# A change to a kernel

A Trainium2 kernel in raw Bass. Each change is traced through the code before it is run; then its result is given, and at the end why.

## The inputs

From the reference program:

~~~python
kernel_name = 'mk_flamingo_gated_d2_seqx_r8_927d6c'
~~~

The reference program's inputs, by name, type and shape:

~~~text
x: float32 [2, 512, 128]
ctx_1024: float32 [2, 154, 128]
g_xattn: float32 [2]
g_ffn: float32 [2]
L0_xattn_Wq: float32 [128, 1024]
L0_xattn_Wk: float32 [128, 1024]
L0_xattn_Wv: float32 [128, 1024]
L0_xattn_Wo: float32 [1024, 128]
L0_xattn_bo: float32 [128]
L0_xattn_q_gamma: float32 [64]
L0_xattn_q_beta: float32 [64]
L0_xattn_k_gamma: float32 [64]
L0_xattn_k_beta: float32 [64]
L0_ffn_w_router: float32 [8, 128]
L0_ffn_w_gate: float32 [256, 128]
L0_ffn_w_down: float32 [8, 128, 256]
L1_xattn_fm_w: float32 [8, 8]
L1_xattn_fm_b: float32 [8]
L1_xattn_fc_w: float32 [128, 256]
L1_xattn_fc_b: float32 [128]
L1_ffn_Wr: float32 [128, 8]
L1_ffn_br: float32 [8]
L1_ffn_W1: float32 [8, 128, 512]
L1_ffn_b1: float32 [8, 512]
L1_ffn_W2: float32 [8, 512, 128]
L1_ffn_b2: float32 [8, 128]
~~~

## The kernel

This version passes the check below. Parts that the changes do not touch are left out, as marked.

~~~python
from contextlib import ExitStack
import numpy as np
import concourse.bass as bass
from concourse import mybir
ALU = mybir.AluOpType
ACT = mybir.ActivationFunctionType
AX = mybir.AxisListType
F32 = mybir.dt.float32
F16 = mybir.dt.float16
BF16 = mybir.dt.bfloat16
U32 = mybir.dt.uint32
P = 128
B, N, D = 2, 512, 128
M = 154
KA, KC, KCP = 128, 26, 32
KW = KA + KCP
TB = N // P
T = B * TB
NH, HD = 16, 64
G = 4
NG = NH // G
GT = B * NG
EPS = 1e-5
# ... lines 24 to 26 left out
FD = 16
R1 = 32
NB = (N * B + E1 * (P - 1)) // P
WS = 64.0
ROWW = 2 * D + 1
ROW = {}
# ... lines 33 to 37 left out
ROWS = _at
def build(nc, x_d, out_d, rows_d, ident_d, tri_d, ctx_d, wq_d, wk_d, wv_d, wo_d, cols_d, fmq_d, unused_d,
          wgate_d, wdown_d, wrouter_d, fcw_d, wr_d, w1_d, b1_d, w2_d, b2_d):
    with ExitStack() as ctx:
        def sb(name, shape, dt=F32):
            return ctx.enter_context(nc.sbuf_tensor(name, shape, dt))
        def sem(name):
            return ctx.enter_context(nc.semaphore(name))
# ... lines 46 to 64 left out
        def row(name):
            a, b = ROW[name]
            return rows[:, a:b]
# ... lines 68 to 89 left out
        mx0 = sb("mx0", [P, 2, TB, R1], F16)
        mx0T = sb("mx0T", [P, 2, N // G], F16)
        ones16 = sb("ones16", [P, R1], F16)
        onesblk = sb("onesblk", [P, P], F16)
# ... lines 94 to 158 left out
        xs_d = nc.dram_tensor("sorted_tokens", (NB * P, ROWW), F32, kind="Internal").ap()
        ps = ctx.enter_context(nc.psum_tensor("ps", [P, 8, 512], F32))
# ... lines 161 to 238 left out
        s_proj = sem("projection_in_psum")
        s_sqr = sem("squares")
        s_ss = sem("square_sums")
        s_ry = sem("head_rsqrt")
        s_km = sem("keys_normalised")
        s_km2 = sem("keys_doubled")
        s_vh = sem("values_hi")
        s_vl = sem("values_lo")
        s_kt = sem("keys_transposed")
        s_kf = sem("keys_f32")
        s_kh = sem("keys_hi")
        s_kl = sem("keys_lo")
        s_qn = sem("queries_normalised")
        s_qh = sem("queries_hi")
        s_ql = sem("queries_lo")
        s_ones = sem("constant_columns")
        s_vz0 = sem("value_tables_set")
        s_mz = sem("maxima_table_zeroed")
        s_fin = sem("out_stored")
        s_qt = sem("queries_transposed")
        s_qea = sem("queries_out_act")
        s_qed = sem("queries_out_dve")
        s_s1 = sem("scores_for_max")
        s_mx = sem("maxima")
        s_mt = sem("maxima_transposed")
        s_md = sem("maxima_in_stacks")
        s_s2 = sem("scores")
        s_e = sem("exps")
        s_eh = sem("exps_hi")
        s_el = sem("exps_lo")
        s_pv = sem("weighted_values")
        s_st = sem("sums_transposed")
        s_o0 = sem("heads_normalised")
        s_wo = sem("attention_projected")
        s_mv = sem("ln_statistics")
        s_bo = sem("bias_added")
        s_x = sem("residual_updated")
        JOBS = (("kv", 0), ("kv", 1), ("q", 0), ("q", 1), ("q", 2), ("q", 3), ("kv", 2), ("kv", 3),
                ("q", 4), ("q", 5), ("q", 6), ("q", 7))
        NJ = len(JOBS)
        KTJOB = (3, 4, 5, 6, 9, 10, 11, 12)
        PROJ = []
        for _n in range(NJ):
            kind, i = JOBS[_n]
            PROJ.append(("k" if kind == "kv" else "q", i))
            if _n and JOBS[_n - 1][0] == "kv":
                PROJ.append(("km", JOBS[_n - 1][1]))
            if kind == "kv":
                PROJ.append(("v", i))
        def tail_values(part, b, j):
            lo = R1 * j
            return vcb0[lo:lo + KC, part, NG * b:NG * b + NG, :, lo:lo + R1]
        def tail_of(pv, j):
            return pv.rearrange("p (g j) (a d) -> p g j a d", j=G, a=2)[R1 * j:R1 * j + KC, :, j]
        def job_of(what, i):
            return JOBS.index(("q" if what == "q" else "kv", i))
        def pair(n):
            b = 2 * (n % 3)
            return ps[:, b:b + 2, :]
        def pair_of(what, i):
            return pair(PROJ.index((what, i)))
        q_stack = qs.rearrange("p t h a d -> p t h (a d)")
        def busy(pe, bank, n):
            for _ in range(n):
                pe.matmul(ps[:, bank, :], ident16[:], ident16[:].unsqueeze(1).to_broadcast([P, N // P, P]), start=True, stop=True)
        def groups():
            return range(-2, GT + 1)
        def where(g, j):
            return G * g + j, g // NG, G * (g % NG) + j
        def q_bank(g, half):
            return 4 if g == 0 and half else 5
        SLOTS = (0, 1, 2, G, 3)
        SL = len(SLOTS)
        def s_bank(n):
            return 2 + n % 2
        def attention_pe(pe):
            def scores_for_max(g, j):
                i, b, h = where(g, j)
                if j == 0:
                    pe.wait_ge(s_qed, g + 1)
                if j == 2:
                    pe.wait_ge(s_qea, g + 1)
                for half in range(2):
                    if i:
                        pe.wait_ge(s_mx, 2 * (i - 1) + half + 1)
                    for u in range(2):
                        t = 2 * half + u
                        last = pe.matmul(ps[:, half, u * M:u * M + M], qT[:, g % 3, j, t * P:t * P + P],
                                         kT[:, 0, b, h, 0:M], start=True, stop=True)
                    last.then_inc(s_s1, 1)
            def scores(g, n):
                slot = SLOTS[n]
                n += SL * g
                if slot == 0:
                    pe.wait_ge(s_md, 64 * (g + 1))
                if n >= 2:
                    pe.wait_ge(s_eh, n - 1)
                for w in range(2):
                    if slot < G:
                        i, b, h = where(g, slot)
                        last = pe.matmul(ps[:, s_bank(n), :], kT[:, w, b, h, 0:KA], qT[:, g % 3, slot, :],
                                         start=(w == 0), stop=(w == 1))
                    else:
                        for j in range(G):
                            i, b, h = where(g, j)
                            last = pe.matmul(ps[KCP * j:KCP * j + KCP, s_bank(n), :], kT[:, w, b, h, KA:KW],
                                             qT[:, g % 3, j, :], start=(w == 0), stop=(w == 1),
                                             tile_position=(0, KCP * j))
                last.then_inc(s_s2, 1)
            def queries_in(g, half):
                if g % NG == 0 and half == 0:
                    pe.wait_ge(s_ql, TB * (g // NG + 1))
                    pe.wait_ge(s_kl, NG * (g // NG + 1))
                if g and half:
                    pe.wait_ge(s_qed, g + 1)
                elif g:
                    pe.wait_ge(s_qea, g)
                o = ps[:, q_bank(g, half), :].bitcast(F16)
                for u in range(2):
                    h = G * (g % NG) + 2 * half + u
                    for t in range(TB):
                        last = pe.transpose(o[:, u * N + t * P:u * N + t * P + P],
                                            q_stack[:, TB * (g // NG) + t, h, :], ident16[:])
                last.then_inc(s_qt, 1)
            def summed(g):
                pe.wait_ge(s_el, SL * (g + 1))
                if g:
                    pe.wait_ge(s_st, g)
                for part, e in enumerate((eh, el)):
                    for j in range(G):
                        pe.matmul(ps[R1 * j:R1 * j + R1, 4, :], ones16[:], e[:, g % 2, j, :], start=(part == 0), stop=False,
                                  tile_position=(0, R1 * j))
                for part, e in enumerate((eh, el)):
                    last = pe.matmul(ps[:, 4, :], onesblk[:], e[:, g % 2, G, :], start=False, stop=(part == 1))
                last.then_inc(s_pv, 1)
            def times_values(g, half):
                b = g // NG
                if g:
                    pe.wait_ge(s_o0, 2 * (g - 1) + half + 1)
                for n, (e, v) in enumerate(((eh, 0), (eh, 1), (el, 0))):
                    for j in range(G):
                        h = G * (g % NG) + j
                        pe.matmul(ps[R1 * j:R1 * j + R1, 6 + half, :], va[:, v, b, h, R1 * half:R1 * half + R1],
                                  e[:, g % 2, j, :], start=(n == 0), stop=False, tile_position=(0, R1 * j))
                for n, (e, v) in enumerate(((eh, 0), (eh, 1), (el, 0))):
                    last = pe.matmul(ps[:, 6 + half, :], vcb0[:, v, g, half, :], e[:, g % 2, G, :],
                                     start=False, stop=(n == 2))
                last.then_inc(s_pv, 1)
            def projected(t, out, groups):
                for g in groups:
                    for half in range(2):
                        last = pe.matmul(out, o0[:, g, half, (t % TB) * P:(t % TB + 1) * P],
                                         wo[:, (2 * (g % NG) + half) * P:(2 * (g % NG) + half + 1) * P],
                                         start=(g % NG == 0 and half == 0), stop=(g % NG == NG - 1 and half == 1))
                return last
            for it in groups():
                ahead, now, behind = 0 <= it + 1 < GT, 0 <= it < GT, 0 <= it - 1 < GT
                if it == 0:
                    pe.wait_ge(s_qn, 2 * T)
                    pe.wait_ge(s_mt, 1)
                    busy(pe, 2, 8)
                if now:
                    scores(it, 0)
                if ahead:
                    scores_for_max(it + 1, 1)
                if now:
                    scores(it, 1)
                if ahead:
                    scores_for_max(it + 1, 2)
                if now:
                    scores(it, 2)
                if ahead:
                    scores_for_max(it + 1, 3)
                if behind:
                    summed(it - 1)
                    times_values(it - 1, 0)
                if now:
                    scores(it, 3)
                if it + 2 < GT:
                    queries_in(it + 2, 0)
                if behind:
                    times_values(it - 1, 1)
                if now:
                    scores(it, 4)
                if it + 2 < GT:
                    scores_for_max(it + 2, 0)
                    queries_in(it + 2, 1)
                if it in (GT - 2, GT - 1):
                    pe.wait_ge(s_qea, GT)
                    pe.wait_ge(s_qed, GT)
                    pe.wait_ge(s_o0, 2 * NG)
                    pe.wait_ge(dma["wo"], 16)
                    for t in range(2 * (it - GT + 2), 2 * (it - GT + 2) + 2):
                        projected(t, ps[:, 5, t * P:t * P + P], range(NG)).then_inc(s_wo, 1)
            pe.wait_ge(s_mx, 2 * G * GT)
            pe.wait_ge(s_eh, SL * GT)
            pe.wait_ge(s_o0, 2 * GT - 2)
            for t in range(TB, T):
                projected(t, ps[:, t - TB, 0:D], range(NG, GT - 1))
            pe.wait_ge(s_o0, 2 * GT)
            for t in range(TB, T):
                projected(t, ps[:, t - TB, 0:D], (GT - 1,)).then_inc(s_wo, 1)
        def queries_out(eng, g, half):
            o = ps[:, q_bank(g, half), :].bitcast(F16).rearrange("p (u n) -> p u n", u=2)
            dst = qT[:, g % 3, 2 * half:2 * half + 2, :]
            eng.wait_ge(s_qt, 2 * g + half + 1)
            if half == 1:
                eng.activation(dst, o, ACT.Copy).then_inc(s_qea, 1)
            else:
                eng.tensor_copy(dst, o).then_inc(s_qed, 1)
        def maxima_to_stacks(sp, g):
            sp.wait_ge(s_mt, g + 1)
            for q in range(P // R1):
                sp.dma_start(qT[P - 1:P, g % 3, :, :].rearrange("p j (t q n) -> p (j t) q n", t=TB, q=P // R1)[:, :, q, :],
                             mx0T[R1 * q:R1 * q + G, g % 2, :].rearrange("p (t n) -> p t n", n=R1)).then_inc(s_md, 16)
        def attention_act(act):
            for it in groups():
                if it == 0:
                    act.wait_ge(s_kl, GT)
                for n in range(SL):
                    if not 0 <= it < GT:
                        continue
                    slot, i = SLOTS[n], SL * it + n
                    act.wait_ge(s_s2, i + 1)
                    if it:
                        act.wait_ge(s_el, i - SL + 1)
                    act.activation(e32[:, slot, :], ps[:, s_bank(i), :], ACT.Exp).then_inc(s_e, 1)
                    if it >= 2:
                        act.wait_ge(s_pv, 3 * (it - 1))
                    act.activation(eh[:, it % 2, slot, :], ps[:, s_bank(i), :], ACT.Exp).then_inc(s_eh, 1)
                if it + 2 < GT:
                    queries_out(act, it + 2, 1)
        def attention_pool(pool, beside):
            for g in range(GT):
                for n, slot in enumerate(SLOTS):
                    pool.wait_ge(s_eh, SL * g + n + 1)
                    if g >= 2:
                        pool.wait_ge(s_pv, 3 * (g - 1))
                    pool.tensor_tensor(el[:, g % 2, slot, :], e32[:, slot, :], eh[:, g % 2, slot, :],
                                       ALU.subtract).then_inc(s_el, 1)
                beside(g)
        def attention_dve(dve, link, midway):
            def maxima(g, heads):
                for j in heads:
                    i = G * g + j
                    if j == 0 and g >= 2:
                        dve.wait_ge(s_mt, g - 1)
                    for half in range(2):
                        dve.wait_ge(s_s1, 2 * i + half + 1)
                        dve.tensor_reduce(mx0[:, g % 2, 2 * half:2 * half + 2, j],
                                          ps[:, half, 0:2 * M].rearrange("p (u m) -> p u m", u=2),
                                          AX.X, ALU.max).then_inc(s_mx, 1)
            def maxima_transposed(g):
                dve.wait_ge(s_mx, 2 * G * (g + 1))
                if g >= 2:
                    dve.wait_ge(s_md, 64 * (g - 1))
                dve.transpose(mx0T[:, g % 2, :], mx0[:, g % 2].rearrange("p t r -> p (t r)")).then_inc(s_mt, 1)
            def weighted(g):
                dve.wait_ge(s_pv, 3 * g + 1)
                if g:
                    dve.wait_ge(s_o0, 2 * g)
                dve.transpose(s0T.rearrange("p i r -> p (i r)"), ps[:, 4, :]).then_inc(s_st, 1)
                dve.wait_ge(s_st, g + 1)
                link(dve.reciprocal(rs0[:], s0T[:, :, 0]))
                link(dve.transpose(s0R, rs0[:].unsqueeze(2).to_broadcast([P, N // R1, R1])))
                for half in range(2):
                    if half and g + 3 < GT:
                        queries_out(dve, g + 3, 0)
                    dve.wait_ge(s_pv, 3 * g + half + 2)
                    dve.tensor_tensor(o0[:, g, half, :], ps[:, 6 + half, :], s0R, ALU.mult).then_inc(s_o0, 1)
            dve.wait_ge(s_mz, 1)
            for it in groups():
                if 0 <= it + 1 < GT:
                    maxima(it + 1, range(1, G))
                    maxima_transposed(it + 1)
                if 0 <= it - 1 < GT:
                    weighted(it - 1)
                if it + 2 < GT:
                    if it < 1:
                        queries_out(dve, it + 2, 0)
                    maxima(it + 2, (0,))
                if it == GT - 1:
                    midway()
        def z_bank(g):
            return 5 if g == 1 else 4
        def max_bank(n, u):
            return u if n in (0, 2, 4, 6) else 6 + u
        def max_bank_read(n, u):
            return 2 * (n - (2 if n < 2 * TB else 1)) + u + 1
        def query_features(pe, g):
            if g == 0:
                pe.wait_ge(s_xf, 5)
                pe.wait_ge(dma["fcw"], 16)
            if g == NG:
                pe.wait_ge(s_xf, 6)
            if g == 2:
                pe.wait_ge(s_fq, 1)
            if g >= 3:
                pe.wait_ge(s_ebc, g - 2)
            pe.matmul(ps[:, z_bank(g), :], fmq[:, g % NG].rearrange("p j r -> p (j r)"),
                      xnT[:, N * (g // NG):N * (g // NG) + N], start=True, stop=True).then_inc(s_zq, 1)
        def features_pe(pe):
            def scores_for_max(g, t):
                if t == 0:
                    pe.wait_ge(s_fq, g + 1)
                    if g == 0:
                        pe.wait_ge(s_yw, 2 * T - 2)
                for u in range(2):
                    if g or t >= 2:
                        pe.wait_ge(s_mxb, max_bank_read(TB * g + t, u))
                    lo, hi = 2 * R1 * u, 2 * R1 * u + 2 * R1
                    pe.matmul(ps[:, max_bank(TB * g + t, u), 0:2 * M], qT1[lo:hi, g, t * P:t * P + P], kb[lo:hi, g, 2 * u:2 * u + 2, 0:M],
                              start=True, stop=True, tile_position=(lo, 0)).then_inc(s_s1b, 1)
            def scores(g):
                pe.wait_ge(s_mdb[g % 2], 64 * (g // 2 + 1))
                if g == 0:
                    pe.wait_ge(s_mxb, 2 * 6 + 2)
                    pe.wait_ge(s_yw, 2 * T)
                for j in range(G):
                    if g:
                        pe.wait_ge(s_eb, G * (g - 1) + j + 1)
                    lo, hi = R1 * j, R1 * j + R1
                    pe.matmul(ps[:, j, :], kb[lo:hi, g, j, 0:KA], qT1[lo:hi, g, :], start=True, stop=True,
                              tile_position=(lo, 0)).then_inc(s_sb, 1)
            def scores_c(g):
                pe.wait_ge(s_kc, 1)
                if g:
                    pe.wait_ge(s_ebc, g)
                if g == GT - 2:
                    pe.wait_ge(s_x, 3)
                pe.matmul(ps[:, 4, :], kc[:, g, :], qT1[:, g, :], start=True, stop=True).then_inc(s_sbc, 1)
            def times_values(g):
                b, h = g // NG, G * (g % NG)
                if g == 0:
                    pe.wait_ge(s_fv, 10)
                    pe.wait_ge(s_vz, 5)
                    pe.wait_ge(s_xf, 6)
                else:
                    pe.wait_ge(s_ut, g)
                for j in range(G):
                    pe.wait_ge(s_eb, G * g + j + 1)
                    pe.matmul(ps[R1 * j:R1 * j + R1, 5, :], va1[:, b, h + j, :], e1[g % 2][:, j, :], start=True, stop=False,
                              tile_position=(0, R1 * j))
            def times_tail_values(g):
                pe.wait_ge(s_ebc, g + 1)
                pe.matmul(ps[:, 5, :], vcb[:, g // NG, g % NG, :], e1[g % 2][:, G, :], start=False, stop=True)\
                    .then_inc(s_u1, 1)
            def projected(t, out, groups):
                for g in groups:
                    last = pe.matmul(out, o1[:, g, (t % TB) * P:(t % TB + 1) * P], fcw[:, g % NG],
                                     start=(g % NG == 0), stop=(g % NG == NG - 1))
                return last
            query_features(pe, 1)
            for t in range(TB):
                scores_for_max(0, t)
            query_features(pe, 2)
            pe.wait_ge(s_yw, 2 * T)
            for t in range(TB):
                scores_for_max(1, t)
                busy(pe, 2, 1)
            for it in range(GT + 1):
                now, ahead = it < GT, it + 2 < GT
                if now:
                    scores(it)
                if ahead:
                    scores_for_max(it + 2, 0)
                if now:
                    scores_c(it)
                if ahead:
                    scores_for_max(it + 2, 1)
                if it:
                    times_values(it - 1)
                if ahead:
                    scores_for_max(it + 2, 2)
                if it:
                    times_tail_values(it - 1)
                if ahead:
                    scores_for_max(it + 2, 3)
                if it == 0:
                    ln_pe(pe, 2, 1)
# ... lines 619 to 632 left out
        def maxima_to_rows(sp, g):
            sp.wait_ge(s_mtb, g + 1)
            for q in range(P // R1):
                sp.dma_start(qT1[0:P:R1, g, :].rearrange("p (t q n) -> p t q n", t=TB, q=P // R1)[:, :, q, :],
                             mxT[R1 * q:R1 * q + G, g % 2, :].rearrange("p (t n) -> p t n", t=TB)).then_inc(s_mdb[g % 2], 16)
        def features_act(act, beside, first, late):
            def query_features(g):
                act.wait_ge(s_zq, g + 1)
                act.activation(qT1[:, g, :], ps[:, z_bank(g), :], ACT.Exp, bias=fbias[:, 0:1],
                               scale=cols[:, 0:1]).then_inc(s_fq, 1)
# ... lines 643 to 676 left out
            def weighted(g):
                dve.wait_ge(s_u1, g + 1)
                dve.transpose(u1.rearrange("p i r -> p (i r)"), ps[:, 5, :]).then_inc(s_ut, 1)
                dve.wait_ge(s_ut, g + 1)
                link(dve.reciprocal(rs1[:], u1[:, :, FD]))
                link(dve.tensor_tensor(u2[:, :, 0:FD], u1[:, :, 0:FD], rs1[:].unsqueeze(2).to_broadcast([P, N // R1, FD]),
                                       ALU.mult))
                dve.transpose(o1[:, g, :], u2.rearrange("p i r -> p (i r)")).then_inc(s_o1, 1)
# ... lines 685 to 694 left out
        def ln_count(k, u):
            return 2 * k + u if k else 1
        def ln_tiles(k, u):
            return range(TB * u, TB * u + TB) if k else range(T)
        def ln_bank(k, u):
            return 5 if (k, u) == (2, 1) else 6 + u
        def ln_pe(pe, k, u):
            for t in ln_tiles(k, u):
                pe.wait_ge(s_xn, T * k + t + 1)
                pe.transpose(ps[:, ln_bank(k, t // TB), (t % 4) * P:(t % 4 + 1) * P], pay[:, t, 0:D] if k == 3 else xn[:, t, :],
                             ident[:]).then_inc(s_xt, 1)
        def halves(ap):
            return (ap[:, 0:N], ap[:, N:2 * N])
        def ln_act(act, k, u):
            act.wait_ge(s_xt, T * k + TB * (u + 1))
            act.activation(halves(xnT if k else xnT0)[u], ps[:, ln_bank(k, u), :], ACT.Copy).then_inc(s_xf, 1)
            if k == 1:
                act.activation(halves(xh[:, 0, :])[u], ps[:, 6 + u, :], ACT.Copy).then_inc(s_xhi, 1)
        def ln_dve(dve, u):
            dve.wait_ge(s_xhi, u + 1)
            dve.tensor_tensor(halves(xh[:, 1, :])[u], ps[:, 6 + u, :], halves(xh[:, 0, :])[u],
                              ALU.subtract).then_inc(s_xlo, 1)
        def router_pe(pe, k, u):
            pe.wait_ge(dma["small"], 5 * 16)
            pe.wait_ge(s_xf, 4 * k + 2 + u + 1)
            for t in ln_tiles(1, u):
                last = pe.matmul(ps[:, 5, t * 8:t * 8 + 8], xnT[:, t * P:t * P + P], wrt[:, k, :], start=True, stop=True)
            if u:
                last.then_inc(s_rt, 1)
        LG, EX, GA, MA, MB, KM, CO, TM = range(8)
        def wide(ap):
            return ap.unsqueeze(2).to_broadcast([P, T, 8])
        def iota():
            return rows[:, ROW["iota"][0]:ROW["iota"][1]].unsqueeze(1).to_broadcast([P, T, 8])
# ... lines 729 to 746 left out
                def chosen(out):
                    return dve.scalar_tensor_tensor(out=out, in0=iota(), scalar=-8.0, in1=wide(g1[:, 3, :]), op0=ALU.add,
                                                    op1=ALU.is_equal)
# ... lines 750 to 768 left out
        def gates_act(act, k):
            act.wait_ge(s_gm, k + 1)
            act.activation(gt[:, EX], gt[:, LG], ACT.Exp).then_inc(s_ge, 1)
# ... lines 772 to 811 left out
        def heads(ap):
            return ap.rearrange("p (h d) -> p h d", d=HD)
        def bc(ap, shape, axis):
            return ap.unsqueeze(axis).to_broadcast(shape)
        @block.vector
        def _(dve):
            links = [0]
            reciprocals = [0]
            def link(ins, to=None):
                if to is not None:
                    reciprocals[0] += 1
                    ins.then_inc(to, 1)
                    dve.wait_ge(to, reciprocals[0])
                    return
                links[0] += 1
                ins.then_inc(s_dve, 1)
                dve.wait_ge(s_dve, links[0])
            def rsqrt_newton(y, v, t):
                link(dve.tensor_tensor(t, y, y, ALU.mult))
                link(dve.scalar_tensor_tensor(out=t, in0=t, scalar=-0.5, in1=v, op0=ALU.mult, op1=ALU.mult))
                return dve.scalar_tensor_tensor(out=y, in0=t, scalar=1.5, in1=y, op0=ALU.add, op1=ALU.mult)
            def residual(k, u):
                dve.wait_ge(s_wo, T * k + TB * (u + 1))
                dve.wait_ge(s_bo, 2 * k + 2)
                xs = x[:, TB * u:TB * u + TB, :]
                added = ps[:, 0:TB, 0:D] if u else ps[:, 5 - k, :].rearrange("p (t d) -> p t d", t=TB)
                dve.scalar_tensor_tensor(out=xs, in0=added,
                                         scalar=th[:, k:k + 1], in1=xs, op0=ALU.mult, op1=ALU.add).then_inc(s_x, 1)
                dve.wait_ge(s_x, 2 * k + u + 1)
                statistics_of(range(TB * u, TB * u + TB))
            def statistics_of(tiles):
                for t in tiles:
                    i = dve.bn_stats(st[:, t, :], x[:, t, :])
                link(i)
                for t in tiles:
                    i = dve.bn_aggr(mv[:, t, :], st[:, t, :])
                i.then_inc(s_mv, 1)
            def ln_variance(k, u):
                a, c = ln_tiles(k, u)[0], ln_tiles(k, u)[-1] + 1
                dve.wait_ge(s_mv, ln_count(k, u))
                dve.tensor_scalar(lnv[:, 0, a:c], mv[:, a:c, 1], 1.0, EPS, ALU.mult, ALU.add).then_inc(s_lv, 1)
            def ln_scale(k, u):
                a, c = ln_tiles(k, u)[0], ln_tiles(k, u)[-1] + 1
                dve.wait_ge(s_ly, ln_count(k, u))
                link(rsqrt_newton(lnv[:, 1, a:c], lnv[:, 0, a:c], lnv[:, 2, a:c]))
                for t in ln_tiles(k, u):
                    dve.tensor_scalar(pay[:, t, 0:D] if k == 3 else xn[:, t, :], x[:, t, :], mv[:, t, 0:1], lnv[:, 1, t:t + 1],
                                      ALU.subtract, ALU.mult).then_inc(s_xn, 1)
            def minus_means(w, i):
                link(dve.tensor_reduce(hmean[:, i, :], heads(w), AX.X, ALU.add, negate=True))
                return dve.tensor_scalar(hmean[:, i, :], hmean[:, i, :], 1.0 / HD, None, ALU.mult)
# ... lines 863 to 868 left out
            L = HD - 1
# ... lines 870 to 887 left out
            def counted(ins):
                links[0] += 1
                ins.then_inc(s_dve, 1)
                return links[0]
            def statistics(n):
                now, behind = n < NJ, 0 <= n - 1 < NJ
                if now:
                    kind, i = JOBS[n]
# ... lines 896 to 899 left out
                def summed(half):
                    dve.wait_ge(s_sqr, 2 * n + half + 1)
                    hs = slice(half * NH // 2, (half + 1) * NH // 2)
                    return dve.tensor_reduce(dst[:, hs], heads(sq[:, n % 2, :])[:, hs, :], AX.X, ALU.add)
# ... lines 904 to 918 left out
                    dve.wait_ge(s_dve, scaled)
                    link(dve.scalar_tensor_tensor(out=y, in0=t, scalar=1.5, in1=y, op0=ALU.add, op1=ALU.mult))
            def normalised(n):
                kind, i = JOBS[n]
                if kind == "kv":
                    if i == 2:
                        dve.wait_ge(s_kt, NG)
                    for half in range(2):
                        hs = slice(half * NH // 2, (half + 1) * NH // 2)
                        dve.wait_ge(s_proj, 2 * PROJ.index(("km", i)) + half + 1)
                        dve.tensor_tensor(km[:, i % 2, hs, 0, :], heads(pair_of("km", i)[:, half, :]),
                                          bc(ssk[:, 1, i, hs], [P, NH // 2, HD], 2), ALU.mult).then_inc(s_km, 1)
                else:
                    if i >= 2:
                        dve.wait_ge(s_qh, i - 1)
                        dve.wait_ge(s_ql, i - 1)
                    for half in range(2):
                        hs = slice(half * NH // 2, (half + 1) * NH // 2)
                        dve.tensor_tensor(qn[:, i % 2, hs, :], heads(pair_of("q", i)[:, half, :]),
                                          bc(ssq[:, 1, i, hs], [P, NH // 2, HD], 2), ALU.mult).then_inc(s_qn, 1)
            for n in range(NJ + 2):
                statistics(n)
                if n == 0:
                    dve.wait_ge(dma["wq"], 16)
                    minus_means(wq, 1).then_inc(s_wc, 1)
                if 0 <= n - 1 < NJ:
                    normalised(n - 1)
                if n < NJ and JOBS[n][0] == "kv":
                    c = JOBS[n][1]
                    dve.wait_ge(s_vh, c + 1)
                    pv = pair_of("v", c).rearrange("p a (h d) -> p (a h) d", d=HD)
                    if c % 2:
                        for j in range(G):
                            last = dve.tensor_tensor(tail_values(1, c // 2, j), tail_of(pv, j), tail_values(0, c // 2, j),
                                                     ALU.subtract)
                    else:
                        last = dve.tensor_tensor(va[:, 1, c // 2], pv, va[:, 0, c // 2], ALU.subtract)
                    last.then_inc(s_vl, 1)
                if n == 0:
                    ln_variance(0, 0)
                    ln_scale(0, 0)
            attention_dve(dve, link, lambda: residual(0, 0))
            ln_variance(1, 0)
            ln_scale(1, 0)
            residual(0, 1)
            ln_variance(1, 1)
            ln_dve(dve, 0)
            ln_scale(1, 1)
            ln_dve(dve, 1)
            def hidden_lo(u):
                for c in range(2):
                    dve.wait_ge(s_h0, 2 * u + c + 1)
                    dve.tensor_tensor(hh0[:, c, 1, u * N:u * N + N], hs[:, c, u * N:u * N + N],
                                      hh0[:, c, 0, u * N:u * N + N], ALU.subtract).then_inc(s_l0, 1)
# ... lines 973 to 983 left out
            def after(count):
                dve.wait_ge(s_dve, count)
# ... lines 986 to 1044 left out
            def midway():
                residual(1, 0)
                ln_variance(3, 0)
# ... lines 1048 to 1055 left out
            NBL, FIRST, BASE, END = range(4)
            def w8(ap, axis):
                return ap.unsqueeze(axis).to_broadcast([P, 8, 8])
            link(dve.tensor_tensor(e88[:], w8(total, 2), w8(row("k128"), 1), ALU.is_gt))
            link(dve.tensor_reduce(e8[:, NBL], e88[:], AX.X, ALU.add))
            link(dve.tensor_tensor(e88[:], w8(e8[:, NBL], 1), row("before").rearrange("p (a b) -> p a b", a=8), ALU.mult))
# ... lines 1062 to 1082 left out
            def tokens_lo(q):
                b0, b1 = 4 * q, min(4 * q + 4, NB)
                dve.wait_ge(s_bh, q + 1)
                dve.tensor_tensor(xsT[:, 1, b0 * P:b1 * P], ps[:, 6 + q % 2, 0:(b1 - b0) * P], xsT[:, 0, b0 * P:b1 * P],
                                  ALU.subtract).then_inc(s_bl, 1)
# ... lines 1088 to 1110 left out
        def _(pool):
# ... lines 1112 to 1114 left out
            def cast(dst, src):
                return pool.tensor_scalar(dst, src, 1.0, 0.0, ALU.mult, ALU.add)
# ... lines 1117 to 1143 left out
            pool.memset(km[:, :, :, 1, HD - 1:HD], 0.0).then_inc(s_ones, 1)
            for n in range(NJ + 2):
                if 0 <= n - 1 < NJ and JOBS[n - 1][0] == "kv":
                    c = JOBS[n - 1][1]
                    pool.wait_ge(s_km, 2 * (c + 1))
                    if c == 2:
                        pool.wait_ge(s_kt, NG)
                    cast(km[:, c % 2, :, 1, 0:HD - 1], km[:, c % 2, :, 0, 0:HD - 1]).then_inc(s_km2, 1)
                if 0 <= n - 2 < NJ and JOBS[n - 2][0] == "q":
                    t = JOBS[n - 2][1]
                    pool.wait_ge(s_qh, t + 1)
# ... lines 1155 to 1158 left out
                if n in KTJOB:
                    g = KTJOB.index(n)
                    pool.wait_ge(s_kf, g + 1)
                    b, h = g // NG, G * (g % NG)
                    pool.wait_ge(s_kh, g + 1)
# ... lines 1164 to 1167 left out
            def beside0(g):
                if g == 3:
                    pool.wait_ge(s_tanh, 1)
                    pool.wait_ge(s_xn, T)
                    pool.tensor_scalar(obo[:, 0, :], row("bo"), th[:, 0:1], 0.0, ALU.mult, ALU.add).then_inc(s_bo, 1)
                    pool.wait_ge(s_bo, 1)
                    pool.tensor_tensor(x[:], x[:], obo[:, 0, :].unsqueeze(1).to_broadcast([P, T, D]),
                                       ALU.add).then_inc(s_bo, 1)
            attention_pool(pool, beside0)
            links = [0]
            def link(ins):
                links[0] += 1
                ins.then_inc(s_pool, 1)
                pool.wait_ge(s_pool, links[0])
# ... lines 1182 to 1207 left out
            def weights_lo(e):
                pool.wait_ge(s_wh, e + 1)
                for v in range(2):
                    pool.tensor_tensor(w1s[:, e, 1, 512 * v:512 * v + 512], w1f[:, e % 2, v, :],
                                       w1s[:, e, 0, 512 * v:512 * v + 512], ALU.subtract).then_inc(s_wl, 1)
# ... lines 1213 to 1220 left out
            def scattered(b):
                pool.wait_ge(s_ye, b + 1)
                if b % 4 == 0:
                    pool.wait_ge(s_ii, b // 4 + 1)
                pool.indirect_dma_start(out=out_d, out_offset=bass.IndirectOffsetOnAxis(
                    ap=ids_i[:, b:b + 1], axis=0), in_=ys_rows[:, b, :], in_offset=None, bounds_check=B * N - 1, oob_is_err=False)\
                    .then_inc(s_fin, 16)
            for b in range(NB):
                scattered(b)
        @block.scalar
        def _(act):
            links = [0]
            def link(ins):
                links[0] += 1
                ins.then_inc(s_act, 1)
                act.wait_ge(s_act, links[0])
            def rsqrt_first(y, v):
                link(act.activation(y, v, ACT.Ln))
                return act.activation(y, y, ACT.Exp, scale=-0.5)
            def inverse(k, u):
                a, c = ln_tiles(k, u)[0], ln_tiles(k, u)[-1] + 1
                act.wait_ge(s_lv, ln_count(k, u))
                rsqrt_first(lnv[:, 1, a:c], lnv[:, 0, a:c]).then_inc(s_ly, 1)
# ... lines 1244 to 1246 left out
            act.preload_act_table_set("natural_log_exp_and_others")
            for n in range(NJ + 2):
                if n < NJ:
                    kind, i = JOBS[n]
                    what = "k" if kind == "kv" else "q"
                    if n >= 2:
                        act.wait_ge(s_ss, n - 1)
                    for half in range(2):
                        act.wait_ge(s_proj, 2 * PROJ.index((what, i)) + half + 1)
                        act.activation(sq[:, n % 2, half * 512:half * 512 + 512], pair_of(what, i)[:, half, :],
                                       ACT.Square).then_inc(s_sqr, 1)
                if 0 <= n - 1 < NJ:
                    kind, i = JOBS[n - 1]
                    act.wait_ge(s_ss, n)
                    st_ = ssk if kind == "kv" else ssq
                    rsqrt_first(st_[:, 1, i, :], st_[:, 0, i, :]).then_inc(s_ry, 1)
                if n < NJ and JOBS[n][0] == "kv":
                    c = JOBS[n][1]
                    act.wait_ge(s_proj, 2 * (PROJ.index(("v", c)) + 1))
# ... lines 1266 to 1275 left out
                if n == 1:
                    ln_act(act, 0, 0)
                    ln_act(act, 0, 1)
                if 0 <= n - 2 < NJ and JOBS[n - 2][0] == "q":
                    t = JOBS[n - 2][1]
                    act.wait_ge(s_qn, 2 * (t + 1))
                    act.activation(qs[:, t, :, 0, 0:HD - 1], qn[:, t % 2, :, 0:HD - 1], ACT.Copy).then_inc(s_qh, 1)
                if n in KTJOB:
# ... lines 1284 to 1288 left out
                    act.activation(kf[:, g % 2, :, :].rearrange("p (a h) k -> p a (h k)", a=2),
                                   ps[:, 6:8, 0:2 * KW], ACT.Identity, bias=coc[:]).then_inc(s_kf, 1)
                    act.wait_ge(s_kf, g + 1)
                    b, h = g // NG, G * (g % NG)
                    act.activation(kT[:, 0, b, h:h + G, :], kf[:, g % 2, :, :], ACT.Copy).then_inc(s_kh, 1)
# ... lines 1294 to 1310 left out
            def key_features(r):
                i0, i1 = 3 * r, min(3 * r + 3, GT)
                act.wait_ge(s_zk, r + 1)
                for j in range(G):
                    lo, hi = R1 * j, R1 * j + R1
                    act.activation(kb[lo:hi, i0:i1, j, 0:M],
                                   ps[lo:hi, 6 + r % 2, 0:(i1 - i0) * M].rearrange("p (i m) -> p i m", m=M), ACT.Exp,
                                   bias=fbias[lo:hi, 1:2], scale=cols[lo:hi, 0:1]).then_inc(s_fk, 1)
# ... lines 1319 to 1333 left out
            def weights_hi(e):
                act.wait_ge(dma_e[e % 2], 32 * (e // 2 + 1))
                act.activation(w1s[:, e, 0, :], w1f[:, e % 2].rearrange("p v n -> p (v n)"), ACT.Copy).then_inc(s_wh, 1)
# ... lines 1337 to 1342 left out
            def tokens_hi(q):
                b0, b1 = 4 * q, min(4 * q + 4, NB)
                act.wait_ge(s_bt, q + 1)
                act.activation(xsT[:, 0, b0 * P:b1 * P], ps[:, 6 + q % 2, 0:(b1 - b0) * P], ACT.Copy).then_inc(s_bh, 1)
# ... lines 1347 to 1363 left out
        def _(pe):
# ... lines 1365 to 1367 left out
            def project(n, x, w):
                for half in range(2):
                    banks_free(n - 3, half)
                    pe.matmul(pair(n)[:, half, :], x, w[:, half * 512:half * 512 + 512], start=True, stop=True)\
                        .then_inc(s_proj, 1)
            def keys_transposed(g):
                b, h0 = g // NG, G * (g % NG)
                if g == 0:
                    pe.wait_ge(s_ones, 3)
                    pe.wait_ge(s_xf, 2)
                else:
                    pe.wait_ge(s_kf, g)
                pe.wait_ge(s_km2, 2 * b + 2)
                for j in range(G):
                    for c, (w, at) in enumerate(((KA, 0), (KCP, KA))):
                        o = (j % 2) * KW + at
                        last = pe.transpose(ps[:, 6 + j // 2, o:o + w],
                                            km[0:w, c, h0 + j].rearrange("p a d -> p (a d)"), ident[0:w, 0:w])
                last.then_inc(s_kt, 1)
            def banks_free(n, half):
                if n < 0:
                    return
                what, i = PROJ[n]
                if what == "k":
                    pe.wait_ge(s_sqr, 2 * job_of(what, i) + half + 1)
                elif what == "km":
                    pe.wait_ge(s_km, 2 * i + half + 1)
                elif what == "v":
                    pe.wait_ge(s_vl, i + 1)
                else:
                    pe.wait_ge(s_qn, 2 * i + half + 1)
            pe.wait_ge(dma["ctx"], 16)
            for n, (what, i) in enumerate(PROJ):
                if n == 0:
                    pe.wait_ge(s_wc, 1)
                if (what, i) == ("km", 0):
                    pe.wait_ge(s_wkm, 3)
                if (what, i) == ("v", 0):
                    pe.wait_ge(dma["wv"], 16)
                if (what, i) == ("q", 0):
                    pe.wait_ge(s_xf, 1)
                    pe.wait_ge(s_wc, 3)
                if (what, i) == ("q", TB):
                    pe.wait_ge(s_xf, 2)
                if what == "q":
                    project(n, xnT0[:, i * P:i * P + P], wq)
                else:
                    project(n, ctxT[:, i, :], {"k": wk, "km": wkm, "v": wv}[what])
                if (what, i) == ("v", 1):
                    pe.wait_ge(s_coc, 1)
                    ln_pe(pe, 0, 0)
                if what in "qv" and job_of(what, i) in KTJOB:
                    keys_transposed(KTJOB.index(job_of(what, i)))
            keys_transposed(GT - 1)
            pe.wait_ge(s_qn, 2 * T - 2)
            pe.wait_ge(s_kf, GT)
            pe.wait_ge(s_ones, 2)
            pe.wait_ge(s_vz0, 3 + G)
            pe.wait_ge(s_cst, 2)
            attention_pe(pe)
            HILO = ((0, 0), (0, 1), (1, 0))
            ln_pe(pe, 1, 0)
            pe.wait_ge(dma["fmq"], 16)
            for c in range(2 * B):
                last = pe.matmul(ps[:, 4, c * P:(c + 1) * P], ctx2[:, c * P:(c + 1) * P],
                                 fmq.rearrange("p g j r -> p (g j) r")[:, :, FD:FD + 8], start=True, stop=True)
            last.then_inc(s_zv, 1)
            router_pe(pe, 0, 0)
            pe.wait_ge(s_mv, ln_count(1, 1))
            busy(pe, 7, 3)
            ln_pe(pe, 1, 1)
            pe.wait_ge(s_x, 2)
            pe.wait_ge(s_wg, 1)
            for u in range(2):
                pe.wait_ge(s_xlo, u + 1)
                for c in range(2):
                    for i, (w, a) in enumerate(HILO):
                        last = pe.matmul(ps[:, 2 * u + c, :], wgs[:, w, c * P:(c + 1) * P],
                                         xh[:, a, u * 512:u * 512 + 512], start=(i == 0), stop=(i == 2))
                    last.then_inc(s_hp, 1)
                if u == 0:
                    router_pe(pe, 0, 1)
            def positions():
                pe.wait_ge(s_mk, 1)
                for t in range(T):
                    for u in range(t + 1):
                        last = pe.matmul(ps[:, 5, t * 8:t * 8 + 8], trib[:] if u == t else onesb[:], maskb[:, u, :],
                                         start=(u == 0), stop=(u == t))
                last.then_inc(s_cum, 1)
            def key_features(r):
                if r == 2:
                    pe.wait_ge(s_fk, G)
                for n, i in enumerate(range(3 * r, min(3 * r + 3, GT))):
                    last = pe.matmul(ps[:, 6 + r % 2, n * M:n * M + M], fmq[:, i % NG].rearrange("p j r -> p (j r)"),
                                     ctx2[:, 2 * P * (i // NG):2 * P * (i // NG) + M], start=True, stop=True)
                last.then_inc(s_zk, 1)
# ... lines 1464 to 1492 left out
            ln_pe(pe, 3, 0)
            busy(pe, 7, 2)
            router_pe(pe, 1, 0)
            pe.wait_ge(s_mv, ln_count(3, 1))
            busy(pe, 7, 2)
            pe.wait_ge(s_ly, ln_count(3, 1))
            busy(pe, 7, 2)
            ln_pe(pe, 3, 1)
            busy(pe, 4, 2)
            router_pe(pe, 1, 1)
            busy(pe, 4, 3)
            pe.wait_ge(s_gm, 2)
            busy(pe, 4, 4)
            pe.wait_ge(s_mk, 2)
            for t in range(T):
# ... lines 1508 to 1515 left out
            def block_in(q):
                pe.wait_ge(s_xl[q], 16)
                if q >= 2:
                    pe.wait_ge(s_bl, q - 1)
                for b in range(4 * q, min(4 * q + 4, NB)):
                    last = pe.transpose(ps[:, 6 + q % 2, (b % 4) * P:(b % 4 + 1) * P], xs_rows[:, b, 0:D], ident[:])
                last.then_inc(s_bt, 1)
            def block_hidden(b):
                if b >= 2:
                    pe.wait_ge(s_h1, HC1 * (b - 1))
                for c in range(HC1):
                    for i, (v, a) in enumerate(HILO):
                        w = w1s[:, bass.ds(expert[b], 1), v, c * P:(c + 1) * P].rearrange("p a n -> p (a n)")
                        last = pe.matmul(ps[:, b % 2, c * P:(c + 1) * P], w, xsT[:, a, b * P:(b + 1) * P],
                                         start=(i == 0), stop=(i == 2))
                last.then_inc(s_h1p, 1)
            def block_output(b):
# ... lines 1533 to 1536 left out
                pe.matmul(ps[:, 2 + b % 2, 0:2 * D], oh8[:, b:b + 1].to_broadcast([E1, P]),
                          b2hl[:].rearrange("e v n -> e (v n)"), start=True, stop=False)
                for c in range(HC1):
                    w = w1s[:, bass.ds(expert[b], 1), :, 512 + c * P:512 + (c + 1) * P].rearrange("p a v n -> p (a v) n")
                    for a in ((0, 1) if c == 0 else (1, 0)):
                        last = pe.matmul(y[:, 0:2 - a, :], hT[:, b % 4, a, c * P:(c + 1) * P], w[:, 0:2 - a, :],
                                         start=False, stop=(c == HC1 - 1 and a == 0))
                last.then_inc(s_y1, 1)
            pe.wait_ge(s_sc[0], 16 * TB)
            busy(pe, 0, 9)
            pe.wait_ge(s_sc[1], 16 * TB)
            busy(pe, 0, 6)
            pe.wait_ge(s_wl, 2 * E1)
            pe.wait_ge(s_oh, 1)
# ... lines 1551 to 1562 left out
NAMES = ("rows", "ident", "tri", "ctx", "wq", "wk", "wv", "wo", "cols", "fmq", "unused", "wgate", "wdown", "wrouter",
         "fcw", "wr", "w1", "b1", "w2", "b2")
def laid_out(i):
    f = {k: np.asarray(v) for k, v in i.items()}
    row = np.zeros((1, ROWS), np.float32)
    for name, v in (("bo", f["L0_xattn_bo"]), ("gq", f["L0_xattn_q_gamma"]), ("bq", f["L0_xattn_q_beta"]),
                    ("gk", f["L0_xattn_k_gamma"]), ("bk", f["L0_xattn_k_beta"]), ("gx", f["g_xattn"]),
                    ("gf", f["g_ffn"]), ("fmb", np.tile(f["L1_xattn_fm_b"], NH)), ("fcb", f["L1_xattn_fc_b"]),
# ... lines 1571 to 1590 left out
    cols[:, FD:R1, 1] = np.tile(f["L1_xattn_fm_b"], 2)
# ... lines 1592 to 1603 left out
def kernel(**inputs):
    from concourse import bacc
    from concourse.bass_utils import run_bass_kernel_spmd
    nc = bacc.Bacc("TRN2", target_bir_lowering=False, num_devices=1)
    arrays = {k: np.ascontiguousarray(v) for k, v in laid_out(inputs).items()}
    aps = {k: nc.dram_tensor(k + "_in", v.shape, mybir.dt.from_np(v.dtype), kind="ExternalInput").ap()
           for k, v in arrays.items()}
    out = nc.dram_tensor("out", (B * N, D), F32, kind="ExternalOutput").ap()
    build(nc, aps["x"], out, *[aps[k] for k in NAMES])
    r = run_bass_kernel_spmd(nc, [{k + "_in": v for k, v in arrays.items()}], core_ids=[0])
    return r.results[0]["out"].reshape(B, N, D)
~~~

## The check

Each version is built for the chip and then run in the instruction-level simulator with its race detector on. The run must end, and the outputs must be finite and agree with the reference within bounds. A version can fail by a data race, a semaphore race, a deadlock, NaN or inf, wrong values, a read of memory that it has not written, or a refusal by the build. The simulator fills memory that was never written with NaN and refuses most reads of bytes that still belong to an earlier tile. The race detector takes semaphore waits and drains, with what follows from them, as order. Queue order serves between TensorE's matmuls and transposes, except in the row-tile case below; on another engine it does not order a compute instruction's write after an earlier compute instruction's read, whatever the distance. It also counts as data races, when nothing orders them, two engines on one PSUM bank and 32-partition quadrant, reads included; two matmuls from different row tiles of one tiling mode into one bank and quadrant; and two Pool instructions in which different Q7 cores both read or both write the same 16 partitions, the cores being counted from each operand's start partition. A wait on an engine's compute instruction covers its earlier compute instructions. Most reads of SBUF or PSUM bytes last written under another tensor's name are refused, padding included.

## Change 1, to the kernel above

~~~diff
--- before.py
+++ after.py
@@ -261,7 +261,7 @@
         s_s1 = sem("scores_for_max")
         s_mx = sem("maxima")
         s_mt = sem("maxima_transposed")
-        s_md = sem("maxima_in_stacks")
+        s_md = [sem(f"maxima_in_stacks{r}") for r in range(2)]
         s_s2 = sem("scores")
         s_e = sem("exps")
         s_eh = sem("exps_hi")
@@ -330,7 +330,7 @@
                 slot = SLOTS[n]
                 n += SL * g
                 if slot == 0:
-                    pe.wait_ge(s_md, 64 * (g + 1))
+                    pe.wait_ge(s_md[g % 2], 64 * (g // 2 + 1))
                 if n >= 2:
                     pe.wait_ge(s_eh, n - 1)
                 for w in range(2):
@@ -375,6 +375,8 @@
                 b = g // NG
                 if g:
                     pe.wait_ge(s_o0, 2 * (g - 1) + half + 1)
+                elif half == 0:
+                    pe.wait_ge(s_kf, GT)
                 for n, (e, v) in enumerate(((eh, 0), (eh, 1), (el, 0))):
                     for j in range(G):
                         h = G * (g % NG) + j
@@ -394,9 +396,8 @@
             for it in groups():
                 ahead, now, behind = 0 <= it + 1 < GT, 0 <= it < GT, 0 <= it - 1 < GT
                 if it == 0:
+                    ahead = False
                     pe.wait_ge(s_qn, 2 * T)
-                    pe.wait_ge(s_mt, 1)
-                    busy(pe, 2, 8)
                 if now:
                     scores(it, 0)
                 if ahead:
@@ -420,9 +421,16 @@
                     times_values(it - 1, 1)
                 if now:
                     scores(it, 4)
-                if it + 2 < GT:
+                if it == -2:
+                    queries_in(0, 1)
+                    pe.wait_ge(s_qn, 2 * T - 2)
+                    scores_for_max(0, 0)
+                elif it + 2 < GT:
                     scores_for_max(it + 2, 0)
                     queries_in(it + 2, 1)
+                if it == -1:
+                    for j in range(1, G):
+                        scores_for_max(1, j)
                 if it in (GT - 2, GT - 1):
                     pe.wait_ge(s_qea, GT)
                     pe.wait_ge(s_qed, GT)
@@ -450,7 +458,7 @@
             sp.wait_ge(s_mt, g + 1)
             for q in range(P // R1):
                 sp.dma_start(qT[P - 1:P, g % 3, :, :].rearrange("p j (t q n) -> p (j t) q n", t=TB, q=P // R1)[:, :, q, :],
-                             mx0T[R1 * q:R1 * q + G, g % 2, :].rearrange("p (t n) -> p t n", n=R1)).then_inc(s_md, 16)
+                             mx0T[R1 * q:R1 * q + G, g % 2, :].rearrange("p (t n) -> p t n", n=R1)).then_inc(s_md[g % 2], 16)
         def attention_act(act):
             for it in groups():
                 if it == 0:
@@ -491,7 +499,7 @@
             def maxima_transposed(g):
                 dve.wait_ge(s_mx, 2 * G * (g + 1))
                 if g >= 2:
-                    dve.wait_ge(s_md, 64 * (g - 1))
+                    dve.wait_ge(s_md[g % 2], 64 * (g // 2))
                 dve.transpose(mx0T[:, g % 2, :], mx0[:, g % 2].rearrange("p t r -> p (t r)")).then_inc(s_mt, 1)
             def weighted(g):
                 dve.wait_ge(s_pv, 3 * g + 1)
@@ -514,7 +522,7 @@
                 if 0 <= it - 1 < GT:
                     weighted(it - 1)
                 if it + 2 < GT:
-                    if it < 1:
+                    if -2 < it < 1:
                         queries_out(dve, it + 2, 0)
                     maxima(it + 2, (0,))
                 if it == GT - 1:
@@ -941,6 +949,8 @@
                 if n == 0:
                     dve.wait_ge(dma["wq"], 16)
                     minus_means(wq, 1).then_inc(s_wc, 1)
+                if n - 1 == NJ - 1:
+                    queries_out(dve, 0, 0)
                 if 0 <= n - 1 < NJ:
                     normalised(n - 1)
                 if n < NJ and JOBS[n][0] == "kv":
@@ -1419,8 +1429,7 @@
                 if what in "qv" and job_of(what, i) in KTJOB:
                     keys_transposed(KTJOB.index(job_of(what, i)))
             keys_transposed(GT - 1)
-            pe.wait_ge(s_qn, 2 * T - 2)
-            pe.wait_ge(s_kf, GT)
+            pe.wait_ge(s_qn, 2 * T - 4)
             pe.wait_ge(s_ones, 2)
             pe.wait_ge(s_vz0, 3 + G)
             pe.wait_ge(s_cst, 2)
~~~

### Trace

1. Hunks in order.
 - `s_md` becomes two semaphores.
 - `scores` waits on `s_md[g % 2]` for `64 * (g // 2 + 1)`.
 - `times_values(0, 0)` gains `pe.wait_ge(s_kf, GT)`.
 - At it=0, `ahead = False`, and the `s_mt` wait and `busy` on bank 2 go.
 - At it=-2, `queries_in(0, 1)` and a wait `s_qn >= 14` precede `scores_for_max(0, 0)`; at it=-1, `scores_for_max(1, 1..3)` is added.
 - The DMA increments `s_md[g % 2]`; `maxima_transposed` waits for `64 * (g // 2)` on it.
 - DVE `queries_out(0, 0)` moves from attention at it=-2 to the loop at n=12, before `normalised(11)`.
 - Before attention, PE waits `s_qn >= 12` instead of 14, and the `s_kf` wait is gone there.

2. Constants: T=8, TB=4, NG=4, GT=8, NJ=12, `groups()` is -2..8. PROJ, built by hand: k0 v0 k1 km0 v1 q0 km1 q1 q2 q3 k2 v2 k3 km2 v3 q4 km3 q5 q6 q7, entries 0..19. `pair(n)` gives q5 (17) banks 4,5; q6 (18) banks 0,1; q7 (19) banks 2,3.

3. Do the split counts match? Group 0 brings `s_md[0]` to 64, group 2 to 128; group 1 brings `s_md[1]` to 64, group 7 to 256. `scores(0)` wants 64, `scores(2)` 128, `scores(7)` 64*4=256. `maxima_transposed(2)` wants 64, so DMA 0 has finished with `mx0T` slot 0; `maxima_transposed(7)` wants 192, which is DMA 5. Can group g+2 fill a wait meant for g? Its DMAs wait `s_mt >= g+3`, and that transpose first waits for all 64 of group g. Closed. Groups 0 and 1 can now be in flight together, but on different semaphores, as the Trainium skill's DMA page asks of in-flight transfers.

4. Is bank 5 free for `queries_in(0, 0)` under `s_qn >= 12`? Value 12 is q5, half 1, on DVE. ACT's Square reads of q5 feed the sums, the rsqrt and so that multiply, and are ordered before it. Bank 4 was read by q5 half 0, value 11. Both banks are free. The q stack and keys are covered by `s_ql >= 4` and `s_kl >= 4`.

5. Banks 0,1 for `scores_for_max(0, 0)`: q6 was their last tenant, and `pe.wait_ge(s_qn, 2 * T - 2)` is 14, which is q6 half 1. The operand `qT[:, 0, 0]` is written by the moved copy, and `pe.wait_ge(s_qed, g + 1)` wants 1. Closed. Banks 2,3 for `scores(0, 0)` and `scores(0, 1)`: q7 is covered by the retained `pe.wait_ge(s_qn, 2 * T)`.

6. Does the moved `queries_out(dve, 0, 0)` make a cycle? At n=12 DVE waits `s_qt >= 1`.
 - PE must first issue q7 (bank release `s_km >= 8`, from `normalised(7)` at n=8), then `keys_transposed(7)`, which needs `s_kf >= 7`.
 - ACT gives that at n=11, after `s_qn >= 12` (DVE at n=10) and after PE's `keys_transposed(6)`, which follows q7's projection.
 - `s_km2 >= 4` comes from Pool at n=8; `s_ql` 4 from its trip n=7; `s_kl` 4 from job 6.
 - DVE's `statistics(12)` needs ACT's rsqrt of job 11 at n=12, which needs `s_ss >= 12`, given at n=11. The DVE lines of this are partly left out.
 
 None of these needs q7's normalisation. ACT's trip n=13 waits `s_qn >= 16`, which comes after the copy, but PE's printed waits before `queries_in(0, 0)` ask nothing of that trip.

7. PE also passes `s_ones`, `s_vz0` and `s_cst` before attention. Is any raised only after ACT's or Pool's n=13 trip? That would close a cycle. The increments of `s_vz0` and `s_cst` are in left-out lines; one `s_ones` increment is printed before Pool's loop. Nothing printed shows a late one, so no fault follows.

8. PE at it=-2 goes on: `queries_in(0, 1)` to bank 4 (`s_qt`=2), then `s_qn >= 14` (DVE at n=11, already past), then `s_qed >= 1`. DVE copies without needing `queries_in(0, 1)`. It then does q7, leaves the loop and takes `maxima(0, (0,))` at it=-2. `if -2 < it < 1` keeps the copy from running twice.

9. it=-1. `scores_for_max(0, 1)` waits `s_mx` 1 and 2. j=2 waits `s_qea >= 1`, ACT's copy at it=-2, which waits `s_qt >= 2`; met. `queries_in(1, 0)` writes bank 5 after waiting `s_qea >= 1`. Is the DVE read of bank 5 covered? `s_qed >= 1` was already waited in `scores_for_max(0, 0)` on the same queue. `s_qt` becomes 3. `scores_for_max(1, 0)` waits `s_qed >= 2`: DVE at it=-1 finishes `maxima(0, 1..3)` and the transpose, then copies on `s_qt >= 3`. Its banks want `s_mx` 7 and 8, head 3 of group 0. `queries_in(1, 1)` waits `s_qed >= 2`; `s_qt`=4.

10. Added `scores_for_max(1, 1..3)`: j=1 wants `s_mx` 9, 10, from `maxima(1, (0,))` at DVE it=-1. j=2 wants `s_qea >= 2`, ACT's copy at it=-1 on `s_qt >= 4`, before any exp; its `s_mx` 11, 12 come from DVE at it=0, whose first work is `maxima(1, range(1, G))`. No cycle. `s_s1` still rises in the order i = 4, 5, 6, 7, so `2 * i + half + 1` keeps its meaning.

11. it=0: with `ahead` false, no group-1 score is issued twice. `scores(0, 0)` waits `s_md[0] >= 64`, which implies the removed `s_mt >= 1`. `queries_in(2, 0)` wants `s_qea >= 2`, the last reader of bank 5. DVE, after `maxima_transposed(1)`, copies on `s_qt >= 5`; `scores_for_max(2, 0)` wants `s_qed` 3 and `s_mx` 15, 16. From it=1 the pattern is the earlier one: `scores_for_max(2, 1)` wants `s_mx` 17, 18, from DVE it=0.

12. qT hazards: DMA 1 writes row 127 of slot 1. Both query copies precede it, since PE waited `s_qed` 2 and `s_qea` 2 before the scores whose maxima raise `s_mt` to 2. PE's reads are covered by `s_s1`. Slot 0 is reused by group 3 behind `s_pv`, as printed in `weighted`. Any aliasing of qT is in left-out lines.

13. What did the removed `s_kf >= 8` protect? ACT's read of banks 6,7 for key group 7. PE's next writes there are `times_values(0, 0)` at it=1, directly behind the new `pe.wait_ge(s_kf, GT)`; half 1 follows on the same queue. Keys of batch 1 are first used through group 4, behind `s_kl >= 8`. The dropped `busy` wrote only bank 2, and `scores(0, 0)` starts with `start=True`.

14. Moved copy's legality: `tensor_copy` of an f16 view of PSUM into SBUF on DVE; the Trainium skill's PSUM page allows such reads at element alignment. Bank 5 is being read while PE writes bank 4, a different bank.

15. Weighing: no printed order is broken. The riskiest access is the early DVE read of bank 5 and write of qT amid the projections, closed by `eng.wait_ge(s_qt, 2 * g + half + 1)` and `s_qn >= 12`. The remaining doubt is a late increment of `s_cst` or `s_vz0`. The forecast is that the version passes.

Verdict before the run: it passes the check (chance of passing: 83 in 100).

### Result

The version passed the check. It also gave the right result on a Trainium2 chip.

## Why change 1 passed

A near version failed with a semaphore race:

~~~text
SemaphoreRace: SP (I-78) increments semaphore 224:maxima_in_stacks from 64 to 80 and is not ordered after PE (I-2936)'s wait for it >= 64, which can be met by SP (I-73) (incremented it to 16), SP (I-74) (incremented it to 32), SP (I-75) (incremented it to 48), SP (I-76) (incremented it to 64) and also by SP (I-74) (incremented it to 32), SP (I-75) (incremented it to 48), SP (I-76) (incremented it to 64) and this update: on hardware the wait may pass after either.
~~~

From that version to this one:

~~~diff
--- before.py
+++ after.py
@@ -262,5 +262,5 @@
         s_mx = sem("maxima")
         s_mt = sem("maxima_transposed")
-        s_md = sem("maxima_in_stacks")
+        s_md = [sem(f"maxima_in_stacks{r}") for r in range(2)]
         s_s2 = sem("scores")
         s_e = sem("exps")
@@ -331,5 +331,5 @@
                 n += SL * g
                 if slot == 0:
-                    pe.wait_ge(s_md, 64 * (g + 1))
+                    pe.wait_ge(s_md[g % 2], 64 * (g // 2 + 1))
                 if n >= 2:
                     pe.wait_ge(s_eh, n - 1)
@@ -459,5 +459,5 @@
             for q in range(P // R1):
                 sp.dma_start(qT[P - 1:P, g % 3, :, :].rearrange("p j (t q n) -> p (j t) q n", t=TB, q=P // R1)[:, :, q, :],
-                             mx0T[R1 * q:R1 * q + G, g % 2, :].rearrange("p (t n) -> p t n", n=R1)).then_inc(s_md, 16)
+                             mx0T[R1 * q:R1 * q + G, g % 2, :].rearrange("p (t n) -> p t n", n=R1)).then_inc(s_md[g % 2], 16)
         def attention_act(act):
             for it in groups():
@@ -500,5 +500,5 @@
                 dve.wait_ge(s_mx, 2 * G * (g + 1))
                 if g >= 2:
-                    dve.wait_ge(s_md, 64 * (g - 1))
+                    dve.wait_ge(s_md[g % 2], 64 * (g // 2))
                 dve.transpose(mx0T[:, g % 2, :], mx0[:, g % 2].rearrange("p t r -> p (t r)")).then_inc(s_mt, 1)
             def weighted(g):
~~~

The likeliest break is the new prologue. `scores_for_max(1, j)` for j = 1..3 now runs at it=-1, before `scores(0, 0)` waits for group 0's maxima. So `s_mt` can reach 2, and group 1's four DMAs can start, before PE passes that wait. `maxima_transposed(1)` has no `s_md` wait (`if g >= 2`), so the DMAs of groups 0 and 1 may overlap.

With the near version's single `s_md`, this is what the message reports. I-73 to I-76 bring the semaphore to 64. I-78, likely group 1's first DMA, takes it from 64 to 80 and is unordered with PE's wait for 64, which I-74, I-75, I-76 and I-78 could also meet. PE could then read row 127 of `qT` before one of group 0's copies lands. The rule comes from the message; the DMA page agrees: one semaphore per in-flight slot.

Here `then_inc(s_md[g % 2], 16)` sends group 1 to the other semaphore. The next user of `s_md[0]`, group 2, needs `s_mt >= 3`, and `maxima_transposed(2)` first waits `s_md[0] >= 64`. Its scores for heads 1 to 3 also follow PE's wait on PE's queue. In the kernel before the change, `scores(0, 0)` preceded `scores_for_max(1, 1)`, which kept a single semaphore safe.

The trace in hindsight. Step 3 decided it: it saw that groups 0 and 1 can be in flight together, and closed the parity reuse by `maxima_transposed`'s wait.

Step 12 is incomplete: "Slot 0 is reused by group 3 behind `s_pv`, as printed in `weighted`" shows directly only DVE's half 0 of the query copies. ACT's half 1 runs at it=1, where `if it >= 2` skips the `s_pv` wait. It is held by `s_qt >= 8`, raised by PE's `queries_in(3, 1)` after the reads of slot 0.

Step 7 rested on left-out increments of `s_vz0` and `s_cst`, and step 6 partly on left-out DVE lines. The pass settles the open doubt about a late increment causing a deadlock.

To carry over. When a change moves a producer ahead of the wait on an earlier group's DMAs, check whether the next group's DMAs can increment the same semaphore while ordered neither after that wait nor after the increments it counts. If it is split by parity, check what orders the reuse two groups later.
